# Edge-conditioned graph message passing, layer normalisation and a degree-normalised graph convolution

A Trainium2 kernel in raw Bass, and a series of changes to it. Each change is traced through the code, then its result is given.

The kernel makes three passes over 103125 edges, taken as 101 groups of 1024, for 3125 nodes held in 26 tiles of 128. In the first two passes PE forms edge products from `lhs` and `rhs`, the Vector engine adds gathered rows, ACT applies Relu, and PE sums the messages through one-hot matrices into PSUM, from where the Vector engine adds them to a 64-column window of `aggT`. The third pass propagates normalised features, partly through adjacency blocks built on PE and partly through gathered rows. SP and Pool issue loads and gathers, and a `flag` computed from the index spans selects the fast branch or a general loop on every engine. All order between engines comes from explicit semaphores, counted by group, batch and pass.

## The inputs

The reference program's inputs, by name, type and shape:

~~~text
x: float32 [3125, 128]
src: int32 [103125]
dst: int32 [103125]
edge_attr_32: float32 [103125, 32]
edge_weight: float32 [103125]
L0_gnn_We1: float32 [288, 128]
L0_gnn_be1: float32 [128]
L0_gnn_We2: float32 [128, 128]
L0_gnn_be2: float32 [128]
L0_gnn_bias: float32 [128]
L1_gnn_weight: float32 [128, 128]
L1_gnn_bias: float32 [128]
~~~

## The kernel

This version passes the check below. Parts that the changes do not touch are left out, as marked.

~~~python
import concourse.bass as bass
from concourse import mybir
from contextlib import ExitStack
P = 128
NODES = 3125
EDGES = 103125
CE = 32
TILES = 26
NPAD = TILES * P
CH = 8
HALF = CH // 2
GE = CH * P
NG = -(-EDGES // GE)
PAIRS = (NG - 1) // 2
W = 64
CW = 8
HI = -(-NODES // P)
MID = HI * P // 2
BATCHES = (NG - 5) // 4
OWN_AT = CH - 1
PARTS4 = [(0, 6), (6, 6), (12, 6), (18, 7)]
KEYS = HI * CW
NWIN = -(-NODES // W)
OFF = 8191
BLK = 2 * P
NBLK = NPAD // BLK
EPS = 1e-5
TURN = "EPPEPEP" * 2
SIZE = {"E": 2, "P": 1}
def groups_in(items):
    return sum(SIZE[kind] for kind in items)
TG = groups_in(TURN)
TURNS = NG // TG
E_TURN, P_TURN = TURN.count("E"), TURN.count("P")
E_LAST = E_TURN * TURNS
P_LAST = P_TURN * TURNS
E_LAG, P_LAG = 3, 2
QUADS = [(q, min(4, TILES - q)) for q in range(0, TILES, 4)]
PIECES = [(t, min(7, TILES - t)) for t in range(0, TILES, 7)]
OUT_ACT = [t for t in range(1, 20, 2)]
OUT_DVE = [t for t in range(TILES) if t not in OUT_ACT]
OUTS = [(0, 1), (1, 1), (2, 2)] + QUADS[1:]
FULL = NODES // P
REST = NODES - FULL * P
def build(nc, xT, src_g, src_em, src_row, dst_row, dst_em, w_em, eaT, We1, be1, We2, be2, bias0, W1T, bias1,
          out, p_dram, q_dram, z_dram, base_dram, span_dram, cbase_dram):
    f32, bf16, f16, i32 = mybir.dt.float32, mybir.dt.bfloat16, mybir.dt.float16, mybir.dt.int32
    ALU, ACT, AX = mybir.AluOpType, mybir.ActivationFunctionType, mybir.AxisListType
    ctx = ExitStack()
    with ctx:
        def sb(name, shape, dt=f32):
            return ctx.enter_context(nc.sbuf_tensor(name, shape, dt))
        def sem(name):
            return ctx.enter_context(nc.semaphore(name))
# ... lines 55 to 157 left out
        ps = ctx.enter_context(nc.psum_tensor("ps", [P, 8, 512], f32))
        def hot_bf(s):
            return hot[s][:, :, 1, :].bitcast(bf16)[:, :, 0:W]
        def ps_pre(s, h):
            return ps[:, 2 * s + h, :]
        def ps_agg(s):
            return ps[:, 4 + s, 0:W]
        def ps_cw(s):
            return ps[0:4, 4 + s, W:2 * W]
        ps_own = ps[:, 6, :]
        ps_ids = ps[:, 7, :].bitcast(f16)[:, 0:4 * P]
        const_in = sem("const_in")
        meta_in = sem("meta_in")
        grp_in = sem("grp_in")
        x_in = [sem(f"x_in{i}") for i in range(len(PIECES))]
        xs_in = sem("xs_in")
        wpq_in = sem("wpq_in")
# ... lines 175 to 270 left out
        def again(p, g):
            return p > 0 or type(g) is not int or g >= 2
        def nth(p, g):
            return p * NG + g
        def is_own(g):
            return type(g) is not int or 3 <= g < NG - 2
        def gathered(g):
            return CH - 1 if is_own(g) or g == NG - 1 else CH
        USES = [PAIRS + 1, PAIRS]
        TAILS = [3 * USES[0] + 2, 3 * USES[1] + 2]
        def rows_of(p, s, h, g, k):
            if h == 0:
                return 16 * HALF * used(p, s, k)
            wide = 1 if type(g) is int and g in (0, 1) else 2 if s == 0 or (type(g) is int and g == NG - 2) else 1
            return k * 48 + 16 * (p * TAILS[s] + wide)
        def rows_of3(h, i, at, back=0):
            n = i * (P_TURN // 2) + TURN[:at].count("P") // 2 + 1 - back
            return n * (16 * HALF) + rows_before3(TURN[:at].count("P") % 2, h)
        def rows_before3(slot, h):
            return 2 * (16 * HALF * USES[slot] if h == 0 else 16 * TAILS[slot])
# ... lines 291 to 294 left out
            def four(q):
                step(q * 4 - 1, 1, q * 2, 0, q)
                step(q * 4, 0, q * 2 + 1, 1, q)
                step(q * 4 + 1, 1, q * 2 + 1, 2, q)
                step(q * 4 + 2, 0, q * 2 + 2, 3, q)
# ... lines 300 to 304 left out
        def batch(p, q):
            return p * BATCHES + q
        def used(p, s, k):
            return p * (PAIRS + (1 if s == 0 else 0)) + k
        def turns(eng, step):
            def turn(i):
                for at, kind in enumerate(TURN):
                    step(i, at, i * TG + groups_in(TURN[:at]),
                         i * TURN.count(kind) + TURN[:at].count(kind))
            turn(0)
            with eng.Fori(1, TURNS) as i:
                turn(i)
        def early(i, at):
            n = TURN[:at].count(TURN[at])
            return type(i) is int and i == 0 and n < (E_LAG if TURN[at] == "E" else P_LAG)
        def adds(i, at):
            if type(i) is int and i == 0:
                return sum(SIZE[TURN[a]] for a in range(at + 1) if not early(0, a))
            return i * TG + (groups_in(TURN[:at + 1]) - 2 * E_LAG - P_LAG)
        def place(kind, n):
            return [a for a, k in enumerate(TURN) if k == kind][n]
        def used3(i, at):
            r = TURN[:at].count("P")
            return 2 * (PAIRS + (1 if r % 2 == 0 else 0)) + i * (P_TURN // 2) + r // 2 + 1
        LAST_USE = 2 * (PAIRS + 1) + P_LAST // 2 + 1
        @block.sync
        def _(sp):
            sp.dma_start(dgrp, dst_row.rearrange("(g c p) -> g c p", c=CH, p=P)).then_inc(grp_in, 16)
            sp.dma_start(wpq[:, :, :], We1[0:2 * P, :].rearrange("(a f) n -> f a n", a=2)).then_inc(wpq_in, 16)
            for i in range(0, len(PIECES), 2):
                cols = slice(PIECES[i][0] * P, min(sum(PIECES[i]) * P, NODES))
                sp.dma_start(hT[:, cols], xT[:, cols]).then_inc(x_in[i], 16)
            sp.dma_start(be1_bc[:, :], be1.rearrange("(a n) -> a n", a=1).to_broadcast([P, P])).then_inc(be1_in, 16)
            sp.dma_start(dsts[:, :], dst_em).then_inc(meta_in, 16)
            sp.dma_start(ws[:, :], w_em).then_inc(meta_in, 16)
            sp.dma_start(srcs, src_em).then_inc(meta_in, 16)
            sp.dma_start(bias0_col[:, :], bias0.rearrange("(n a) -> n a", a=1)).then_inc(const_in, 16)
            for s in range(2):
                sp.dma_start(rhs[s][W:W + CE, :], We1[2 * P:2 * P + CE, :]).then_inc(rhs_const[s], 16)
            sp.wait_ge(flag_ready, 1)
            fast = sp.value_load(flag[0:1, 0:1], min_val=0, max_val=1)
            for p in range(3):
                if p < 2:
                    sp.wait_ge(p_copied, 13 * (p + 1))
                    for s in range(2):
                        sp.dma_start(idx[s][:, :], src_g[s, :, :]).then_inc(idx_in[s], 16)
# ... lines 351 to 354 left out
                else:
                    for q, (t0, n) in enumerate(QUADS):
                        sp.wait_ge(z_even, (t0 + n) // 2)
                        sp.wait_ge(z_odd, (t0 + n) // 2)
                        sp.dma_start(z_dram.rearrange("(t p) f -> p t f", p=P)[:, t0:t0 + n, :],
                                     node_b[:, t0:t0 + n, :]).then_inc(z_out, 16)
                if p == 0:
                    sp.dma_start(be2_row[0:1, :], be2.rearrange("(a n) -> a n", a=1)).then_inc(const_in, 16)
                    sp.dma_start(we2[:, :], We2).then_inc(const_in, 16)
                    sp.dma_start(w1t[:, :], W1T).then_inc(const_in, 16)
                    sp.dma_start(bias1_bc[:, :], bias1.rearrange("(a n) -> a n", a=1).to_broadcast([P, P])
                                 ).then_inc(const_in, 16)
                with sp.If(fast == 1):
                    def load(g, s, k, j, q):
                        first = type(g) is int and g < 2
                        old = p > 0 or not first
                        if old:
                            sp.wait_ge(oht_made, nth(p, g) - 1)
                        row = dst_row[bass.ds(g * GE, GE)].rearrange("(a n) -> a n", a=1)
                        sp.dma_start(dbc[s][:, :], row.to_broadcast([W, GE])).then_inc(dbc_in[s], 16)
                        if old:
                            if first:
                                sp.wait_ge(rows_in[s][1], 16 * p * TAILS[s])
                            else:
                                sp.wait_ge(rows_in[s][1], rows_of(p, s, 1, g - 2, k - 1))
                        if not first:
                            sp.dma_start(idx[s][:, :], src_g[bass.ds(g, 1), :, :].rearrange("a p k -> (a p) k")
                                         ).then_inc(idx_in[s], 16)
                        if old:
                            sp.wait_ge(pre_mm, 2 * (nth(p, g) - 1))
                        sp.dma_start(lhs[s][W:W + CE, :], eaT[:, bass.ds(g * GE, GE)]).then_inc(ea_in[s], 16)
                        if type(g) is int and g == 0:
                            sp.wait_ge(q_out, 16 * len(QUADS) * (p + 1))
                        sp.sem_inc(passed, 1)
                        b = sp.value_load(base_row[0:1, bass.ds(g, 1)], min_val=0, max_val=NODES - 1)
                        sp.dma_start(rhs[s][0:W, :], q_dram[bass.ds(b, W), :]).then_inc(qw_in[s], 16)
# ... lines 391 to 428 left out
        def _(pool):
# ... lines 430 to 439 left out
            pool.iota(row_id[:, :], pattern=[[P, HI]], base=-MID, channel_multiplier=1,
                      allow_small_or_imprecise_dtypes=True).then_inc(pool_const, 1)
            pool.memset(cw[:, :], 0.0).then_inc(pool_const, 1)
            pool.memset(aggT[:, :], 0.0).then_inc(pool_const, 1)
            pool.wait_ge(pool_const, 9)
            pool.affine_select(out=ident[:, :], in_=ident[:, :], compare_op=ALU.not_equal, fill=1.0,
                               base=0, pattern=[[-1, P]], channel_multiplier=1).then_inc(pool_const, 1)
            pool.wait_ge(bounds, 10)
            pool.dma_start(base_dram.rearrange("(n a) -> n a", a=1), bint[:, :]).then_inc(base_out, 16)
            pool.dma_start(span_dram.rearrange("(n a) -> n a", a=2), spans[:, :]).then_inc(base_out, 16)
            pool.dma_start(cbase_dram.rearrange("(n a) -> n a", a=CH), cint[:, :]).then_inc(base_out, 16)
            pool.wait_ge(base_out, 48)
            brow = base_dram.rearrange("(a n) -> a n", a=1)
            pool.dma_start(span_row[:, :], span_dram.rearrange("(a n) -> a n", a=1)).then_inc(base_in, 16)
            pool.dma_start(base_row[:, :], brow).then_inc(base_in, 16)
            pool.dma_start(base_bc[:, :], brow.to_broadcast([P, NG])).then_inc(base_in, 16)
            pool.dma_start(cbase, cbase_dram.rearrange("(a n) -> a n", a=1).to_broadcast([P, NG * CH])
                           ).then_inc(base_in, 16)
            pool.wait_ge(flag_ready, 1)
            fast = pool.value_load(flag[0:1, 0:1], min_val=0, max_val=1)
            def rows(out_, table, index):
                return pool.indirect_dma_start(out=out_, out_offset=None, in_=table,
                                               in_offset=bass.IndirectOffsetOnAxis(ap=index, axis=0))
            for p in range(3):
# ... lines 464 to 485 left out
                    def step3(i, at, g, n):
                        if TURN[at] == "P":
                            gather3(TURN[:at].count("P") % 2, used3(i, at),
                                    None if type(i) is int and n < 2 else n - 1)
# ... lines 490 to 509 left out
        def _(pe):
            pe.wait_ge(wpq_in, 16)
            pe.wait_ge(dve_const, 1)
            def pre_products(s, h, own=False):
                for c in range(h * HALF, (h + 1) * HALF):
                    open_ = own and c == OWN_AT
                    last = nc.tensor.matmul(ps_pre(s, h)[:, (c % HALF) * P:(c % HALF + 1) * P],
                                            lhs[s][:, c * P:(c + 1) * P], rhs[s][:, :], start=True, stop=not open_)
                return last
            def tally_products(s):
                for c in range(CH):
                    nc.tensor.matmul(ps_cw(s), tally[s][:, c, :], hot_bf(s)[:, c, :],
                                     start=(c == 0), stop=(c == CH - 1))
            def sum_products(p, s, c0, c1):
                for c in range(c0, c1):
                    last = nc.tensor.matmul(ps_agg(s), (msg if p < 2 else gat)[s][:, c, :],
                                            hot[s][:, c, (0 if p < 2 else 1), :], start=(c == 0), stop=(c == CH - 1))
                return last
            def scatter_products(p, s):
                if p == 0:
                    tally_products(s)
                return sum_products(p, s, 0, CH)
            for p in range(3):
                if p < 2:
                    for a, copied, done in ((0, p_copied, p_mm), (1, q_copied, q_mm)):
                        for j in range(TILES // 2):
# ... lines 536 to 541 left out
                            for t in (2 * j, 2 * j + 1):
                                if a == 0 and p == 0 and t % PIECES[0][1] == 0:
                                    pe.wait_ge(x_in[t // PIECES[0][1]], 16)
                                mm = nc.tensor.matmul(ps[:, 4 * a + j % 4, (t % 2) * P:(t % 2 + 1) * P],
                                                      hT[:, t * P:(t + 1) * P], wpq[:, a, :], start=True, stop=True)
                            mm.then_inc(done, 1)
                    pe.wait_ge(p_copied, 13 * (p + 1))
                    pe.wait_ge(q_copied, 13 * (p + 1))
                if p == 0:
                    pe.wait_ge(flag_ready, 1)
                    fast = pe.value_load(flag[0:1, 0:1], min_val=0, max_val=1)
                    pe.wait_ge(const_in, 16 * 5)
                    pe.wait_ge(pool_const, 10)
                    pe.wait_ge(dve_const, 8)
                    for s in range(2):
                        pe.wait_ge(rhs_const[s], 16)
                if p == 1:
                    for t in range(TILES):
                        mm = nc.tensor.matmul(ps[:, 7, t:t + 1], cw[:, t * P:(t + 1) * P], parts[:, 0:1],
                                              start=True, stop=True)
                    mm.then_inc(deg_mm, 1)
                with pe.If(fast == 1):
                    def turn_ids(q):
                        for i in range(4):
                            col = own_ids[:, bass.ds(q * 4 + 3 + i, 1)].to_broadcast([P, P])
                            tr = nc.tensor.transpose(ps_ids[:, i * P:(i + 1) * P], col, ident16[:, :])
                        tr.then_inc(ids_turned, 1)
                    def own_part(j, q):
# ... lines 570 to 580 left out
                        for t in range(t0, t0 + n):
                            for k in range(3):
                                mm = nc.tensor.matmul(ps_own, p_part[k][:, t, :],
                                                      shot[j % 2][:, t - t0, :, :].rearrange("p j e -> p (j e)"),
                                                      start=(t == 0 and k == 0), stop=(t == HI - 1 and k == 2))
                        mm.then_inc(own_mm, 1)
                    def products(g, s, k, j, q):
                        n = nth(p, g)
# ... lines 589 to 615 left out
                            own_part(j, q)
                        if type(g) is not int:
                            products(g + 1, 1 - s, k + s, (j + 1) % 4, q + 1 if j == 3 else q)
                        elif g < NG - 1:
                            products(g + 1, 1 - s, k + s, (g + 2) % 4, (g + 2) // 4)
                        sums(g, s)
                    def adjacency(q, m, first):
                        n = q * 2 + m
                        for b in range(CH // 2):
                            if b % 2 == 0:
                                pe.wait_ge(ehot_made, 2 * n + b // 2 + 1)
                            if not (first and m == 0):
                                pe.wait_ge(adj_copied, (n - 1) * (CH // 2) + b + 1)
                            for c in (2 * b, 2 * b + 1):
                                mm = nc.tensor.matmul(ps[:, b, (c % 2) * KEYS:(c % 2 + 1) * KEYS],
                                                      low[m][:, c, :], khot[m][:, c, :], start=True, stop=True)
                            mm.then_inc(adj_mm, 1)
                    def block_sums(q, slot, first):
                        pe.wait_ge(adj_copied, (q + 1) * CH)
                        if not first:
                            pe.wait_ge(part_copied, q)
                        for t in range(HI):
                            mm = nc.tensor.matmul(ps[:, 6, 0:P], blocks[slot][:, t, :], node_b[:, t, :],
                                                  start=(t == 0), stop=(t == HI - 1))
                        mm.then_inc(part_mm, 1)
                    def merge_sums(q, slot, added):
                        pe.wait_ge(part_copied, q + 1)
# ... lines 643 to 647 left out
                    def scatter3(m, slot, i, at, added):
                        for h in range(2):
                            pe.wait_ge(rows_in[slot][h], rows_of3(h, i, at) if at is not None else
                                       rows_before3(slot, h) + 16 * HALF * (P_LAST // 2 + 1))
                        pe.wait_ge(photw_made, m + 1)
# ... lines 653 to 664 left out
                        if not (start and r < 1):
                            block_sums(n - 1, (r + 1) % 2, start and r == 1)
                        adjacency(n, 1, False)
                    if p < 2:
                        if p == 0:
                            pe.wait_ge(ids_kept, 2)
                        else:
                            pe.wait_ge(dchain, 1)
                        turn_ids(0)
                        products(0, 0, 1, 1, 0)
                        own_part(0, 0)
                        groups(pe, step)
                    else:
                        turns(pe, step3)
                        done = TG * TURNS - 2 * E_LAG - P_LAG
                        merge_sums(E_LAST - 2, (E_LAST - 2) % 3, done + 2)
                        block_sums(E_LAST - 1, 1, False)
                        merge_sums(E_LAST - 1, (E_LAST - 1) % 3, done + 6)
                        scatter3(P_LAST, 0, None, None, done + 3)
                with pe.Else():
                    with pe.Fori(0, NG) as g:
                        n = nth(p, g)
                        if p < 2:
                            pe.wait_ge(g_lhs, n + 1)
                            pe.wait_ge(g_ea, 16 * (n + 1))
                            pe.wait_ge(g_qw, 16 * (n + 1))
                            for h in range(2):
# ... lines 692 to 700 left out
                def counted(b):
                    if b >= 4:
                        pe.wait_ge(cb_added, b - 3)
                    nc.tensor.matmul(ps[:, b % 4, 0:BLK], be2_row[:, :], cw[:, b * BLK:(b + 1) * BLK],
                                     start=True, stop=True).then_inc(cb_mm, 1)
                def updated(b):
                    nc.tensor.matmul(ps[:, 4 + b % 4, 0:BLK], we2[:, :], aggT[:, b * BLK:(b + 1) * BLK],
                                     start=True, stop=True).then_inc(m_mm, 1)
# ... lines 709 to 754 left out
        def _(act):
# ... lines 756 to 758 left out
            def split_weight(k):
                nc.scalar.copy(w_part[k], ws[:, :] if k == 0 else w_left).then_inc(w_split, 1)
                act.wait_ge(w_split, 2 * k + 1)
                nc.scalar.copy(wp[:, k, :], w_part[k]).then_inc(w_kept, 1)
            for p in range(3):
                if p < 2:
# ... lines 765 to 779 left out
                    if p == 0:
                        act.wait_ge(meta_in, 48)
                        for k in range(3):
                            if k:
                                act.wait_ge(w_split, 2 * k)
                            split_weight(k)
                    else:
                        act.wait_ge(dchain, 3)
                        nc.scalar.activation(dtmp[:, :], dtmp[:, :], ACT.Sqrt).then_inc(ln_std, 1)
                    with act.If(fast == 1):
                        def one_hots(g, s, k):
                            n = nth(p, g)
                            act.wait_ge(dbc_in[s], 16 * used(p, s, k))
# ... lines 793 to 810 left out
                            nc.scalar.activation(m, m, ACT.Relu).then_inc(relu_done, 1)
                            act.wait_ge(pre_added, 2 * n + 2)
                            if added < CH:
                                nc.scalar.activation(msg[s][:, added, :], ps_pre(s, 1)[:, (added % HALF) * P:], ACT.Relu)
                            m = msg[s][:, HALF:added, :]
                            nc.scalar.activation(m, m, ACT.Relu).then_inc(relu_done, 1)
                        for q, (t0, n) in enumerate(QUADS):
                            n = min(n, HI - t0)
                            nc.scalar.copy(p_part[0][:, t0:t0 + n, :], node_a[:, t0:t0 + n, :]).then_inc(part_cut, 1)
                        for q, (t0, n) in enumerate(QUADS):
                            n = min(n, HI - t0)
                            act.wait_ge(part_left, 2 * len(QUADS) * p + q + 1)
                            nc.scalar.copy(p_part[1][:, t0:t0 + n, :], rest[:, t0:t0 + n, :]).then_inc(part_cut, 1)
                        act.wait_ge(rel_ready, 2)
                        one_hots(0, 0, 1)
                        groups(act, relu)
                    with act.Else():
                        with act.Fori(0, NG) as g:
                            act.wait_ge(g_add, 2 * nth(p, g) + 2)
                            nc.scalar.activation(msg[0][:, :, :], msg[0][:, :, :], ACT.Relu).then_inc(g_relu, 1)
                if p == 1:
                    act.wait_ge(p_out, 2 * 16 * len(QUADS))
                    for q, (t0, n) in enumerate(QUADS):
                        act.wait_ge(u_tr, q + 1)
                        nc.scalar.copy(node_a[:, t0:t0 + n, :],
                                       ps[:, q % 4, 0:n * P].rearrange("p (t f) -> p t f", f=P)).then_inc(u_copied, 1)
                    act.wait_ge(ln_var, TILES)
                    nc.scalar.activation(std[:, :], mv[:, :, 1], ACT.Sqrt, bias=eps[:, 0:1]).then_inc(ln_std, 1)
# ... lines 839 to 843 left out
                    for q, (t0, n) in enumerate(QUADS):
                        act.wait_ge(z_tr, q + 1)
                        nc.scalar.copy(aggT[:, t0 * P:(t0 + n) * P], ps[:, q % 4, 0:n * P]).then_inc(z_copied, 1)
            def twice_x():
                act.wait_ge(ln_scale, 4)
                for t in range(1, TILES, 2):
                    nc.scalar.activation(x1[:, t, :], node_a[:, t, :], ACT.Identity, bias=xshift[:, t:t + 1],
                                         scale=xscale[:, t:t + 1]).then_inc(x_odd, 1)
            with act.If(fast == 1):
                def copy_block(q, m, slot, first):
                    if not first:
                        act.wait_ge(part_mm, q - 1)
# ... lines 856 to 861 left out
                def copy_sums(q, first):
                    act.wait_ge(part_mm, q + 1)
                    if not first:
                        act.wait_ge(merge_mm, q)
                    nc.scalar.copy(part[:, :], ps[:, 6, 0:P]).then_inc(part_copied, 1)
# ... lines 867 to 901 left out
        def _(dve):
            V = nc.vector
            V.memset(hT[:, NODES:NPAD], 0.0).then_inc(dve_const, 1)
            V.memset(be2_row[:, :], 0.0).then_inc(dve_const, 1)
            V.memset(parts[:, :], 1.0).then_inc(dve_const, 1)
            dve.wait_ge(dve_const, 3)
            V.memset(parts[0:1, :], 0.0).then_inc(dve_const, 1)
            V.memset(ones[:, :], 1.0).then_inc(dve_const, 1)
            V.memset(eps[:, :], EPS).then_inc(dve_const, 1)
            for s in range(2):
                V.memset(tally[s][:, :, :], 1.0).then_inc(dve_const, 1)
            for s in range(3):
                V.memset(mrg[s][:, :], 0.0).then_inc(mrg_clear, 1)
            dve.wait_ge(grp_in, 16)
            V.tensor_reduce(cmin[:, :], dgrp, AX.X, ALU.min).then_inc(bounds, 1)
            V.scalar_tensor_tensor(dreal, dgrp, float(NODES), dgrp, ALU.is_lt, ALU.mult
                                   ).then_inc(bounds, 1)
            dve.wait_ge(bounds, 2)
            V.tensor_reduce(cmax[:, :], dreal, AX.X, ALU.max).then_inc(bounds, 1)
            V.tensor_reduce(bmin[:, :], cmin[:, :], AX.X, ALU.min).then_inc(bounds, 1)
            V.tensor_copy(cint[:, :], cmin[:, :]).then_inc(bounds, 1)
            dve.wait_ge(bounds, 5)
            V.tensor_reduce(bmax[:, :], cmax[:, :], AX.X, ALU.max).then_inc(bounds, 1)
            V.tensor_tensor(cspan[:, :], cmax[:, :], cmin[:, :], ALU.subtract).then_inc(bounds, 1)
            V.tensor_copy(bint[:, :], bmin[:, :]).then_inc(bounds, 1)
            dve.wait_ge(bounds, 8)
            V.tensor_tensor(spans[:, 0:1], bmax[:, :], bmin[:, :], ALU.subtract).then_inc(bounds, 1)
            V.tensor_reduce(spans[:, 1:2], cspan[:, :], AX.X, ALU.max).then_inc(bounds, 1)
            def flags():
                dve.wait_ge(base_in, 64)
                V.tensor_reduce(span_max[:, :], span_row[:, :].rearrange("a (n k) -> a k n", k=2), AX.X, ALU.max
                                ).then_inc(bounds, 1)
                dve.wait_ge(bounds, 11)
                V.tensor_single_scalar(fits[:, 0:1], span_max[:, 0:1], float(W), ALU.is_lt).then_inc(bounds, 1)
                V.tensor_single_scalar(fits[:, 1:2], span_max[:, 1:2], float(CW), ALU.is_lt).then_inc(bounds, 1)
                dve.wait_ge(bounds, 13)
                V.tensor_tensor(flag[:, :], fits[:, 0:1], fits[:, 1:2], ALU.mult).then_inc(flag_ready, 1)
            def chunk_keys():
                V.tensor_single_scalar(src_hi, srcs, 7, ALU.arith_shift_right).then_inc(chunk_ready, 1)
                V.tensor_single_scalar(srcs, srcs, P - 1, ALU.bitwise_and).then_inc(chunk_ready, 1)
                V.tensor_tensor(key[:, :], dsts[:, :], cbase, ALU.subtract).then_inc(chunk_ready, 1)
                V.tensor_scalar(lane_hi[:, :], lane[:, :], CH * CW - 1, CW.bit_length() - 1, ALU.bitwise_and,
                                ALU.arith_shift_right).then_inc(chunk_ready, 1)
                V.tensor_single_scalar(lane_lo[:, :], lane[:, :], CW - 1, ALU.bitwise_and).then_inc(chunk_ready, 1)
                dve.wait_ge(chunk_ready, 5)
                V.tensor_copy(lo[:, :], srcs).then_inc(chunk_ready, 1)
                V.scalar_tensor_tensor(key[:, :], src_hi, float(CW), key[:, :], ALU.mult, ALU.add
                                       ).then_inc(chunk_ready, 1)
                V.tensor_copy(lane_hif[:, :], lane_hi[:, :]).then_inc(chunk_ready, 1)
                V.tensor_copy(lane_lof[:, :], lane_lo[:, :]).then_inc(chunk_ready, 1)
                dve.wait_ge(chunk_ready, 9)
                V.tensor_scalar(mine[:, :], iota_row[:, 0:CH], lane_hif[:, 0:1], None, ALU.is_equal
                                ).then_inc(chunk_ready, 1)
                dve.wait_ge(chunk_ready, 10)
                V.tensor_tensor(picked.rearrange("r (g c) -> r g c", c=CH), cbase.rearrange("r (g c) -> r g c", c=CH),
                                mine[:, :].unsqueeze(1).to_broadcast([P, NG, CH]), ALU.mult).then_inc(chunk_ready, 1)
                dve.wait_ge(chunk_ready, 11)
                V.tensor_reduce(mcol[:, :], picked.rearrange("r (g c) -> r g c", c=CH), AX.X, ALU.add
# ... lines 960 to 964 left out
            def one_hot(s, ids, window):
                return V.tensor_tensor(hot[s][:, :, 0, :], window[:, :].unsqueeze(1).to_broadcast([P, CH, W]),
                                       ids.unsqueeze(2).to_broadcast([P, CH, W]), ALU.is_equal)
            def tally_up(s, g):
                V.tensor_copy(tally[s][:, :, 1:4].rearrange("p c w -> p w c"), wp[:, :, bass.ds(g * CH, CH)])
                return V.tensor_copy(hot_bf(s), hot[s][:, :, 0, :])
            def weigh(s, g):
                return V.tensor_tensor(hot[s][:, :, 1, :], hot[s][:, :, 0, :],
                                       ws[:, bass.ds(g * CH, CH)].unsqueeze(2).to_broadcast([P, CH, W]), ALU.mult)
            def join():
                dve.wait_ge(m_added, NBLK)
                dve.wait_ge(cb_added, NBLK)
                V.scalar_tensor_tensor(xTs[:, :], hT[:, :], bias0_col[:, 0:1], xTs[:, :], ALU.add, ALU.add
                                       ).then_inc(x_joined, 1)
                dve.wait_ge(ln_std, 1)
                V.reciprocal(dtmp[:, :], dtmp[:, :]).then_inc(dchain, 1)
                dve.wait_ge(dchain, 4)
                V.tensor_tensor(dinv[:, :], dtmp[:, :], dmask[:, :], ALU.mult).then_inc(dchain, 1)
            def fast_steps(eng, scatter_hots, table_parts, vector_step, add_window, p):
                scatter_hots(0, 0)
                table_parts()
                groups(eng, vector_step)
                eng.wait_ge(agg_added, nth(p, NG - 1))
                add_window(NG - 1, 0)
                eng.wait_ge(agg_added, nth(p, NG))
            def weight_left(k):
                dve.wait_ge(w_split, 2 * k + 1)
                V.tensor_tensor(w_left, ws[:, :] if k == 0 else w_left, w_part[k], ALU.subtract).then_inc(w_split, 1)
            def twice_x():
                dve.wait_ge(ln_scale, 4)
                for t in range(0, TILES, 2):
                    V.tensor_scalar(x1[:, t, :], node_a[:, t, :], mv[:, t, 0:1], xscale[:, t:t + 1],
                                    ALU.subtract, ALU.mult).then_inc(x_even, 1)
            dve.wait_ge(be1_in, 16)
            for p in range(3):
                if p < 2:
                    if p:
                        dve.wait_ge(q_out, 16 * len(QUADS))
                    for j in range(TILES // 2):
                        dve.wait_ge(q_mm, 13 * p + j + 1)
                        V.tensor_tensor(node_b[:, 2 * j:2 * j + 2, :],
                                        ps[:, 4 + j % 4, 0:2 * P].rearrange("p (t f) -> p t f", t=2),
                                        be1_bc[:, :].unsqueeze(1).to_broadcast([P, 2, P]), ALU.add
                                        ).then_inc(q_copied, 1)
                    if p == 0:
                        flags()
                        dve.wait_ge(flag_ready, 1)
                        fast = dve.value_load(flag[0:1, 0:1], min_val=0, max_val=1)
                        dve.wait_ge(pool_const, 10)
                        V.tensor_scalar(base_p[:, :], base_bc[:, :], iota_col[:, 0:1], None, ALU.add
                                        ).then_inc(rel_ready, 1)
                        dve.wait_ge(meta_in, 48)
                        V.tensor_tensor(drel[:, :].rearrange("p (g c) -> p g c", c=CH),
                                        dsts[:, :].rearrange("p (g c) -> p g c", c=CH),
                                        base_bc[:, :].unsqueeze(2).to_broadcast([P, NG, CH]), ALU.subtract
                                        ).then_inc(rel_ready, 1)
                    if p == 0:
                        V.tensor_scalar(own_ids[:, :].unsqueeze(2),
# ... lines 1023 to 1026 left out
                        weight_left(1)
                        dve.wait_ge(w_kept, 3)
                        dve.wait_ge(rel_ready, 2)
                        dve.wait_ge(dve_const, 8)
                        dve.wait_ge(const_in, 16 * 5)
                    else:
                        dve.wait_ge(deg_mm, 1)
                        V.tensor_scalar_add(deg[:, :], ps[:, 7, 0:TILES], 1.0).then_inc(dchain, 1)
                        dve.wait_ge(dchain, 1)
                        V.tensor_single_scalar(dmask[:, :], deg[:, :], 0.0, ALU.is_gt).then_inc(dchain, 1)
                        dve.wait_ge(dchain, 2)
                        V.tensor_copy(dtmp[:, :], ones[:, 0:1].to_broadcast([P, TILES])).then_inc(bounds, 1)
                        dve.wait_ge(bounds, 14)
                        V.copy_predicated(dtmp[:, :], dmask[:, :].bitcast(mybir.dt.uint32), deg[:, :]
                                          ).then_inc(dchain, 1)
                        dve.wait_ge(agg_clear, 2)
                with dve.If(fast == 1):
                    def add_window(g, s):
                        n = nth(p, g)
                        dve.sem_inc(passed, 1)
                        b = dve.value_load(base_row[0:1, bass.ds(g, 1)], min_val=0, max_val=NODES - 1)
                        dve.wait_ge(scat_mm, n + 1)
                        if p == 0:
                            c = cw[:, bass.ds(b, W)]
                            V.tensor_tensor(c, c, ps_cw(s), ALU.add)
                        a = aggT[:, bass.ds(b, W)]
                        V.tensor_tensor(a, a, ps_agg(s), ALU.add).then_inc(agg_added, 1)
# ... lines 1054 to 1061 left out
                    def table_parts():
# ... lines 1063 to 1077 left out
                        own_hots(1, 0)
                    def own_hots(j, q):
                        done = batch(p, q) * 4 + j
                        if j == 0:
                            dve.wait_ge(ids_turned, batch(p, q) + 1)
                        if not (p == 0 and type(q) is int and q == 0 and j < 2):
                            dve.wait_ge(own_mm, done - 1)
                        t0, n = PARTS4[j]
                        for t in range(t0, t0 + n):
                            last = V.tensor_scalar(shot[j % 2][:, t - t0, :, :].rearrange("p j e -> p (j e)"), ps_ids,
                                                   row_id[:, t:t + 1], None, ALU.is_equal)
                        last.then_inc(shot_made, 1)
                    def vector_step(g, s, k, j, q):
                        n = nth(p, g)
                        more = type(g) is not int or g < NG - 1
                        if q is not None and j < 3:
                            own_hots(j + 1, q)
                        elif q is not None and not (type(q) is int and q == BATCHES - 1):
                            own_hots(0, q + 1)
                        if again(p, g):
                            dve.wait_ge(scat_mm, n - 1)
                        for h in range(2):
                            dve.wait_ge(rows_in[s][h], rows_of(p, s, h, g, k))
                            dve.wait_ge(pre_mm, 2 * n + h + 1)
                            c0, c1 = h * HALF, min((h + 1) * HALF, gathered(g))
                            V.tensor_tensor(msg[s][:, c0:c1, :],
                                            ps_pre(s, h)[:, 0:(c1 - c0) * P].rearrange("p (c f) -> p c f", f=P),
                                            gat[s][:, c0:c1, :], ALU.add).then_inc(pre_added, 1)
                        if type(g) is not int or g > 0:
                            if again(p, g):
                                dve.wait_ge(agg_added, n - 1)
                            add_window(g - 1, 1 - s)
                        if more:
                            scatter_hots(g + 1, 1 - s)
                        if type(g) is int and g == 1:
                            (chunk_keys if p == 0 else join)()
                    def add_sums(kind, g, n, bank, before):
                        if before is None:
                            dve.wait_ge(z_copied, len(QUADS))
                        for m in range(SIZE[kind]):
                            dve.sem_inc(passed, 1)
                            b = dve.value_load(base_row[0:1, bass.ds(g + m, 1)], min_val=0, max_val=NODES - 1)
                            dve.wait_ge(merge_mm if kind == "E" else pscat_mm, n + 1)
                            if before is not None or m > 0:
                                dve.wait_ge(sums_added, m if before is None else before + m)
                            a = aggT[:, bass.ds(b, W)]
                            V.tensor_tensor(a, a, ps[:, bank, m * W:(m + 1) * W], ALU.add).then_inc(sums_added, 1)
                    def e_hots(g, q, m, first):
                        if not first:
                            dve.wait_ge(adj_mm, ((q - 1) * 2 + m + 1) * (CH // 2))
                        for c in range(CH):
# ... lines 1129 to 1132 left out
                            if c % HALF == HALF - 1:
                                last.then_inc(ehot_made, 1)
                    def e_windows(g, q, slot, first):
                        if not first:
                            dve.wait_ge(merge_mm, q - 2)
# ... lines 1138 to 1143 left out
                        last.then_inc(mrg_made, 1)
                    def p_hots(g, m, slot, first):
                        if not first:
                            dve.wait_ge(pscat_mm, m - 1)
                        one_hot(slot, drel[:, bass.ds(g * CH, CH)], iota_row).then_inc(phot_made, 1)
                        dve.wait_ge(phot_made, m + 1)
                        weigh(slot, g).then_inc(photw_made, 1)
                    def back(kind, r, at):
                        r -= E_LAG if kind == "E" else P_LAG
                        per = E_TURN if kind == "E" else P_TURN
                        here = groups_in(TURN[:at])
                        return here - groups_in(TURN[:place(kind, r % per)]) + (0 if r >= 0 else TG)
# ... lines 1156 to 1187 left out
                    V.memset(scratch[:, :], 0.0).then_inc(agg_clear, 1)
                with dve.Else():
                    if p == 2:
                        dve.wait_ge(z_copied, len(QUADS))
                        twice_x()
                    if p == 1:
                        join()
                    if p == 0:
                        chunk_keys()
                        V.memset(lhs[0][0:W, :], 0.0).then_inc(g_group, 1)
                    with dve.Fori(0, NG) as g:
                        n = nth(p, g)
                        dve.wait_ge(g_group, n + 1)
                        if p < 2:
                            V.tensor_single_scalar(idxd[:, :], dsts[:, bass.ds(g * CH, CH)], float(NPAD - 1),
# ... lines 1203 to 1244 left out
                    def tile_stats(t):
                        dve.wait_ge(u_copied, t // 4 + 1)
                        V.bn_stats(stats[:, t, :], node_a[:, t, :]).then_inc(ln_stats, 1)
# ... lines 1248 to 1301 left out
def kernel(**inputs):
# ... lines 1303 to 1324 left out
    args = {n: nc.dram_tensor(n, a.shape, mybir.dt.from_np(a.dtype), kind="ExternalInput").ap()
            for n, a in arrays.items()}
    out = nc.dram_tensor("out", (NODES, P), f32, kind="ExternalOutput").ap()
    scratch = {n: nc.dram_tensor(n, (NPAD, P), f32, kind="Internal").ap() for n in ("p_dram", "q_dram", "z_dram")}
    build(nc, out=out, base_dram=nc.dram_tensor("base_dram", (NG,), i32, kind="Internal").ap(),
          cbase_dram=nc.dram_tensor("cbase_dram", (NG * CH,), i32, kind="Internal").ap(),
          span_dram=nc.dram_tensor("span_dram", (2 * NG,), f32, kind="Internal").ap(), **scratch, **args)
# ... lines 1332 to 1334 left out
~~~

## The check

Each version is built for the chip and then run in the instruction-level simulator with its race detector on. The run must end, and the outputs must be finite and agree with the reference within bounds. A version can fail by a data race (a PSUM bank conflict among them), a semaphore race, a deadlock, NaN or inf, wrong values, a read of memory that it has not written, or a refusal by the build. The simulator fills memory that was never written with NaN and refuses most reads of bytes that still belong to an earlier tile.

## Change 1, to the kernel above

~~~diff
--- before.py
+++ after.py
@@ -18,6 +18,7 @@
 MID = HI * P // 2
 BATCHES = (NG - 5) // 4
 OWN_AT = CH - 1
+DEG_AT = 4 * BATCHES - 2
 PARTS4 = [(0, 6), (6, 6), (12, 6), (18, 7)]
 KEYS = HI * CW
 NWIN = -(-NODES // W)
@@ -165,6 +166,7 @@
         def ps_cw(s):
             return ps[0:4, 4 + s, W:2 * W]
         ps_own = ps[:, 6, :]
+        ps_deg = ps[:, 7, 0:TILES]
         ps_ids = ps[:, 7, :].bitcast(f16)[:, 0:4 * P]
         const_in = sem("const_in")
         meta_in = sem("meta_in")
@@ -783,7 +785,7 @@
                             if k:
                                 act.wait_ge(w_split, 2 * k)
                             split_weight(k)
-                    else:
+                    def degree_roots():
                         act.wait_ge(dchain, 3)
                         nc.scalar.activation(dtmp[:, :], dtmp[:, :], ACT.Sqrt).then_inc(ln_std, 1)
                     with act.If(fast == 1):
@@ -814,6 +816,8 @@
                                 nc.scalar.activation(msg[s][:, added, :], ps_pre(s, 1)[:, (added % HALF) * P:], ACT.Relu)
                             m = msg[s][:, HALF:added, :]
                             nc.scalar.activation(m, m, ACT.Relu).then_inc(relu_done, 1)
+                            if p == 1 and type(g) is int and g == DEG_AT + 2:
+                                degree_roots()
                         for q, (t0, n) in enumerate(QUADS):
                             n = min(n, HI - t0)
                             nc.scalar.copy(p_part[0][:, t0:t0 + n, :], node_a[:, t0:t0 + n, :]).then_inc(part_cut, 1)
@@ -1030,16 +1034,17 @@
                         dve.wait_ge(dve_const, 8)
                         dve.wait_ge(const_in, 16 * 5)
                     else:
-                        dve.wait_ge(deg_mm, 1)
-                        V.tensor_scalar_add(deg[:, :], ps[:, 7, 0:TILES], 1.0).then_inc(dchain, 1)
-                        dve.wait_ge(dchain, 1)
-                        V.tensor_single_scalar(dmask[:, :], deg[:, :], 0.0, ALU.is_gt).then_inc(dchain, 1)
-                        dve.wait_ge(dchain, 2)
-                        V.tensor_copy(dtmp[:, :], ones[:, 0:1].to_broadcast([P, TILES])).then_inc(bounds, 1)
-                        dve.wait_ge(bounds, 14)
-                        V.copy_predicated(dtmp[:, :], dmask[:, :].bitcast(mybir.dt.uint32), deg[:, :]
-                                          ).then_inc(dchain, 1)
                         dve.wait_ge(agg_clear, 2)
+                def degrees():
+                    dve.wait_ge(deg_mm, 1)
+                    V.tensor_scalar_add(deg[:, :], ps_deg, 1.0).then_inc(dchain, 1)
+                    dve.wait_ge(dchain, 1)
+                    V.tensor_single_scalar(dmask[:, :], deg[:, :], 0.0, ALU.is_gt).then_inc(dchain, 1)
+                    dve.wait_ge(dchain, 2)
+                    V.tensor_copy(dtmp[:, :], ones[:, 0:1].to_broadcast([P, TILES])).then_inc(bounds, 1)
+                    dve.wait_ge(bounds, 14)
+                    V.copy_predicated(dtmp[:, :], dmask[:, :].bitcast(mybir.dt.uint32), deg[:, :]
+                                      ).then_inc(dchain, 1)
                 with dve.If(fast == 1):
                     def add_window(g, s):
                         n = nth(p, g)
@@ -1090,7 +1095,10 @@
                     def vector_step(g, s, k, j, q):
                         n = nth(p, g)
                         more = type(g) is not int or g < NG - 1
-                        if q is not None and j < 3:
+                        first = type(g) is int and g == 0
+                        if first:
+                            pass
+                        elif q is not None and j < 3:
                             own_hots(j + 1, q)
                         elif q is not None and not (type(q) is int and q == BATCHES - 1):
                             own_hots(0, q + 1)
~~~

The change moves the p == 1 degree arithmetic into `degrees()` and `degree_roots()`, the latter run in `relu` at `DEG_AT + 2`, and makes `vector_step` skip `own_hots` at group 0. Two things are to be checked: whether every part of `shot` that `own_part` reads has been made when `shot_made` admits it, and whether `dchain` reaches each count that the engines wait for.

`own_hots` raises `shot_made` once per call, and its `done = batch(p, q) * 4 + j` numbers the parts, so batch 0 of the first pass is complete at count 4. `table_parts` ends with `own_hots(1, 0)`, which brings the count to 2. Group 0 is stepped with `j` = 1 and `q` = 0, so `vector_step` owed `own_hots(2, 0)`; the new `if first:` branch drops it. Group 1 calls `own_hots(3, 0)`, which raises the count only to 3. That count admits part 2, although `shot[0]` still holds part 0.

Part 3 needs count 4. The next call is group 2's `own_hots(0, 1)`, which first waits for `ids_turned` 2. That increment belongs to `turn_ids(1)` on PE, which overwrites the `ps_ids` that batch 0's parts are compared with, so it stands behind the fourth part. PE waits for `shot_made` 4, the Vector engine for `ids_turned` 2, and neither moves.

`dchain` is a second fault: `degrees()` is defined but not called, so `pe.wait_ge(dchain, 1)` cannot pass. That wait belongs to p == 1, which comes after this circle.

Verdict: it deadlocks.

Result: the version deadlocked.

~~~text
DeadlockException: Deadlock detected!
simulate(): machine quiescent with 43 timeline(s) still parked — deadlock:
  core 0 I-1398: parked on SemWait { wait: SyncWait { sync_type: semaphore, id: 149, ant_name: Some("pre_added"), wait_mode: sem_ge_reg, wait_value: None, wait_reg: Some("Pool_tmp_1395") }, receive_overhead_ns: 8 }
  core 0 I-252: parked on SemWait { wait: SyncWait { sync_type: semaphore, id: 148, ant_name: Some("pre_mm"), wait_mode: sem_ge_reg, wait_value: None, wait_reg: Some("SP_tmp_249") }, receive_overhead_ns: 0 }
  core 0 I-3190: parked on DeviceAcquire { device: Engine { engine: PE, component: WAIT_STAGE }, role: OTHER, parts: DeviceParts { mask: 65535, mode: 0 } }
[cut]
~~~

## Change 2, to the kernel above

~~~diff
--- before.py
+++ after.py
@@ -341,6 +341,12 @@
             sp.dma_start(bias0_col[:, :], bias0.rearrange("(n a) -> n a", a=1)).then_inc(const_in, 16)
             for s in range(2):
                 sp.dma_start(rhs[s][W:W + CE, :], We1[2 * P:2 * P + CE, :]).then_inc(rhs_const[s], 16)
+            sp.wait_ge(dve_const, 2)
+            sp.dma_start(be2_row[0:1, :], be2.rearrange("(a n) -> a n", a=1)).then_inc(const_in, 16)
+            sp.dma_start(we2[:, :], We2).then_inc(const_in, 16)
+            sp.dma_start(w1t[:, :], W1T).then_inc(const_in, 16)
+            sp.dma_start(bias1_bc[:, :], bias1.rearrange("(a n) -> a n", a=1).to_broadcast([P, P])
+                         ).then_inc(const_in, 16)
             sp.wait_ge(flag_ready, 1)
             fast = sp.value_load(flag[0:1, 0:1], min_val=0, max_val=1)
             for p in range(3):
@@ -358,12 +364,6 @@
                         sp.wait_ge(z_odd, (t0 + n) // 2)
                         sp.dma_start(z_dram.rearrange("(t p) f -> p t f", p=P)[:, t0:t0 + n, :],
                                      node_b[:, t0:t0 + n, :]).then_inc(z_out, 16)
-                if p == 0:
-                    sp.dma_start(be2_row[0:1, :], be2.rearrange("(a n) -> a n", a=1)).then_inc(const_in, 16)
-                    sp.dma_start(we2[:, :], We2).then_inc(const_in, 16)
-                    sp.dma_start(w1t[:, :], W1T).then_inc(const_in, 16)
-                    sp.dma_start(bias1_bc[:, :], bias1.rearrange("(a n) -> a n", a=1).to_broadcast([P, P])
-                                 ).then_inc(const_in, 16)
                 with sp.If(fast == 1):
                     def load(g, s, k, j, q):
                         first = type(g) is int and g < 2
~~~

The change issues the loads of `be2_row`, `we2`, `w1t` and `bias1_bc` before SP's wait on `flag_ready`, behind a new wait for `dve_const` 2. Two things are to be checked: whether `dve_const` at 2 means the memset of `be2_row` is complete before its load, and whether `const_in` at `16 * 5` still means that all five constant loads have landed.

The Vector engine starts with three memsets, of `hT`, `be2_row` and `parts`, each adding 1 to `dve_const`, and then stops at `dve.wait_ge(dve_const, 3)`. The Trainium skill's PSUM page states that the Vector queue is strict FIFO and that an update attached to an engine instruction fires on its completion. A count of 2 therefore covers the memset of `hT` and the memset of `be2_row`. The load of `be2_row[0:1, :]` stands behind `sp.wait_ge(dve_const, 2)`, so its row lands on top of the zeros. No wait precedes these memsets, so SP's new wait always passes. No other printed line writes `we2`, `w1t` or `bias1_bc`, so those three loads have no earlier write to wait for.

`const_in` receives 16 from `bias0_col` and 16 each from `be2_row`, `we2`, `w1t` and `bias1_bc`: 80 in all. The old block stood under `if p == 0:` and also ran once, so the total is unchanged. PE and the Vector engine wait for `16 * 5`, which is the whole sum. It cannot be reached while any one of the five loads still owes part of its 16.

Verdict: it passes the check.

Result: the version passed the check.

## Change 3, to the kernel above

~~~diff
--- before.py
+++ after.py
@@ -336,8 +336,19 @@
                 sp.dma_start(hT[:, cols], xT[:, cols]).then_inc(x_in[i], 16)
             sp.dma_start(be1_bc[:, :], be1.rearrange("(a n) -> a n", a=1).to_broadcast([P, P])).then_inc(be1_in, 16)
             sp.dma_start(dsts[:, :], dst_em).then_inc(meta_in, 16)
+            sp.wait_ge(bounds, 10)
+            sp.dma_start(base_dram.rearrange("(n a) -> n a", a=1), bint[:, :]).then_inc(base_out, 16)
+            sp.dma_start(span_dram.rearrange("(n a) -> n a", a=2), spans[:, :]).then_inc(base_out, 16)
+            sp.dma_start(cbase_dram.rearrange("(n a) -> n a", a=CH), cint[:, :]).then_inc(base_out, 16)
             sp.dma_start(ws[:, :], w_em).then_inc(meta_in, 16)
             sp.dma_start(srcs, src_em).then_inc(meta_in, 16)
+            sp.wait_ge(base_out, 48)
+            brow = base_dram.rearrange("(a n) -> a n", a=1)
+            sp.dma_start(base_row[:, :], brow).then_inc(base_in, 16)
+            sp.dma_start(base_bc[:, :], brow.to_broadcast([P, NG])).then_inc(base_in, 16)
+            sp.dma_start(span_row[:, :], span_dram.rearrange("(a n) -> a n", a=1)).then_inc(base_in, 16)
+            sp.dma_start(cbase, cbase_dram.rearrange("(a n) -> a n", a=1).to_broadcast([P, NG * CH])
+                         ).then_inc(base_in, 16)
             sp.dma_start(bias0_col[:, :], bias0.rearrange("(n a) -> n a", a=1)).then_inc(const_in, 16)
             for s in range(2):
                 sp.dma_start(rhs[s][W:W + CE, :], We1[2 * P:2 * P + CE, :]).then_inc(rhs_const[s], 16)
@@ -444,17 +455,6 @@
             pool.wait_ge(pool_const, 9)
             pool.affine_select(out=ident[:, :], in_=ident[:, :], compare_op=ALU.not_equal, fill=1.0,
                                base=0, pattern=[[-1, P]], channel_multiplier=1).then_inc(pool_const, 1)
-            pool.wait_ge(bounds, 10)
-            pool.dma_start(base_dram.rearrange("(n a) -> n a", a=1), bint[:, :]).then_inc(base_out, 16)
-            pool.dma_start(span_dram.rearrange("(n a) -> n a", a=2), spans[:, :]).then_inc(base_out, 16)
-            pool.dma_start(cbase_dram.rearrange("(n a) -> n a", a=CH), cint[:, :]).then_inc(base_out, 16)
-            pool.wait_ge(base_out, 48)
-            brow = base_dram.rearrange("(a n) -> a n", a=1)
-            pool.dma_start(span_row[:, :], span_dram.rearrange("(a n) -> a n", a=1)).then_inc(base_in, 16)
-            pool.dma_start(base_row[:, :], brow).then_inc(base_in, 16)
-            pool.dma_start(base_bc[:, :], brow.to_broadcast([P, NG])).then_inc(base_in, 16)
-            pool.dma_start(cbase, cbase_dram.rearrange("(a n) -> a n", a=1).to_broadcast([P, NG * CH])
-                           ).then_inc(base_in, 16)
             pool.wait_ge(flag_ready, 1)
             fast = pool.value_load(flag[0:1, 0:1], min_val=0, max_val=1)
             def rows(out_, table, index):
~~~

The change moves the stores and reloads of the window bases, spans and chunk bases from the Pool queue to SP, among its input loads. Two things are to be checked: whether `bounds` reaches 10 without any load that SP issues after that wait, and whether `base_row`, `base_bc`, `span_row` and `cbase` are free to be written without the earlier order after `pool_const` 9.

`bounds` gets 2 increments from `cmin` and `dreal`, 3 from `cmax`, `bmin` and `cint`, 3 from `bmax`, `cspan` and `bint`, and 2 from the columns of `spans`: 10. The DMA waited for in this chain is `dve.wait_ge(grp_in, 16)`, which is the load of `dgrp`, the first DMA SP issues. The loads of `ws`, `srcs`, `bias0_col` and `rhs` now follow SP's wait, and none of these ten instructions reads them. Count 10 also covers `bint`, `spans` and `cint`, the sources of the three stores.

The three stores add 48 to `base_out`, and `sp.wait_ge(base_out, 48)` holds the reloads until all of them have landed. `pool.wait_ge(pool_const, 9)` stands before the `affine_select`, which rewrites `ident` in place; that is the buffer it orders, and the reloads write others. The four reloads add 64 to `base_in`, and `flags` waits for all 64 before reading `span_row`. `flag_ready` rises only after that, so SP's and the Vector engine's uses behind it find `base_row`, `base_bc` and `cbase` loaded.

Verdict: it passes the check.

Result: the version passed the check.

## Change 4, on top of change 3

~~~diff
--- before.py
+++ after.py
@@ -998,6 +998,8 @@
             dve.wait_ge(be1_in, 16)
             for p in range(3):
                 if p < 2:
+                    if p == 0:
+                        flags()
                     if p:
                         dve.wait_ge(q_out, 16 * len(QUADS))
                     for j in range(TILES // 2):
@@ -1007,7 +1009,6 @@
                                         be1_bc[:, :].unsqueeze(1).to_broadcast([P, 2, P]), ALU.add
                                         ).then_inc(q_copied, 1)
                     if p == 0:
-                        flags()
                         dve.wait_ge(flag_ready, 1)
                         fast = dve.value_load(flag[0:1, 0:1], min_val=0, max_val=1)
                         dve.wait_ge(pool_const, 10)
~~~

The change calls `flags()` ahead of the first pass's loop that fills `node_b`, instead of after it. Two things are to be checked: whether engines released earlier by `flag_ready` still wait for everything they read, and whether `base_in` reaches 64 without depending on any `q_copied` increment that the Vector engine now makes later.

`flag_ready` now rises before the 13 increments of `q_copied`, so an engine can no longer take `node_b` as filled from that count alone. PE waits for `p_copied` and `q_copied` at `13 * (p + 1)` before it looks at `flag_ready`. SP waits for `p_copied` 13 after it, and its first read of `q_dram` stands behind `sp.wait_ge(q_out, 16 * len(QUADS) * (p + 1))`. ACT's first `one_hots` follows `act.wait_ge(rel_ready, 2)`, whose two increments still come after the loop. `base_row` is covered by `base_in` 64, which `flags` waits for before it writes `flag`. Pool's gathers read a table in DRAM, which a DMA fills, and `flag_ready` did not cover that DMA in the old place either.

The path to `base_in` is SP's: `bounds` 10, three stores to `base_out` 48, then four loads of 16. The ten `bounds` increments precede `dve.wait_ge(be1_in, 16)` on the Vector queue, and SP issues the `be1_bc` load before its own wait. No step on that path waits for PE or for `q_copied`. PE may pause on its PSUM banks meanwhile, but the Vector engine leaves `flags` and then drains them. One call still takes `bounds` from 10 to 13.

Verdict: it passes the check.

Result: the version passed the check.

## Change 5, on top of change 4

~~~diff
--- before.py
+++ after.py
@@ -1009,6 +1009,7 @@
                                         be1_bc[:, :].unsqueeze(1).to_broadcast([P, 2, P]), ALU.add
                                         ).then_inc(q_copied, 1)
                     if p == 0:
+                        flags()
                         dve.wait_ge(flag_ready, 1)
                         fast = dve.value_load(flag[0:1, 0:1], min_val=0, max_val=1)
                         dve.wait_ge(pool_const, 10)
~~~

The change adds a second call of `flags()` after the first pass's `node_b` loop, keeping the call before it. Two things are to be checked: whether the waits for `bounds` 11, 13 and 14 order each read after the write it needs in both calls, and whether the second write of `flag` is ordered against every engine's `value_load` of it.

`bounds` stands at 10 when the first `flags()` begins. Its reduce into `span_max` makes 11, and the two comparisons into `fits` make 12 and 13, so the waits for 11 and 13 hold their readers there. The second call starts at 13. Its `V.tensor_reduce(span_max[:, :], ...)` writes `span_max` again and would make 14, but `dve.wait_ge(bounds, 11)` is already satisfied. The comparison into `fits[:, 0:1]` then reads `span_max` with nothing ordering it behind that write. The Trainium skill's VectorE page says that the pipeline drain does not make a same-engine read-after-write safe. This is a data race on `span_max`. On a chip a stale read here would return the first call's equal numbers, because `span_row` has not changed.

The second write of `flag` is a further fault: waits for `flag_ready` 1 admit SP, Pool and PE before it. It stands later on the Vector queue than the comparison. The p == 1 wait for 14 is also met early, with the count at 16, but that lies a pass later.

Verdict: it fails with a data race.

Result: the version failed with a data race.

~~~text
RaceCondition: Single-core race (core 0)
READ(span_max) without proper synchronization with prior op WRITE(span_max) which is DVE instruction #39, but this READ is only synchronized with DVE instructions through #34.
Prior Instruction I-7804 : DVE TensorReduce wait:S[base_in]>=64 out=[dt.float32@span_max_set:[[2, 1], [1, 2]]] in=[dt.float32@span_row_set:[[202, 1], [1, 2], [2, 101]]] op=AluOpType.max axis=AxisListType.X  update:S[bounds]++1
Current Instruction I-7806 : DVE TensorScalarPtr wait:S[bounds]>=11 out=[dt.float32@fits_set:[[2, 1], [1, 1]]] in=[dt.float32@span_max_set:[[2, 1], [1, 1]], 64] op0=AluOpType.is_lt reverse0=False op1=AluOpType.bypass reverse1=False apply_transpose=False is_tensor_scalar_addr=False is_scalar_tensor_tensor=False is_tensor_tensor_scan=False negate_second_output=False  update:S[bounds]++1
~~~
